# A change to a kernel

A Trainium2 kernel in raw Bass. Each change is traced through the code before it is run; then its result is given, and at the end why.

## The inputs

The reference program's inputs, by name, type and shape:

~~~text
x: float32 [512, 512]
src: int32 [8192]
dst: int32 [8192]
edge_attr_8: float32 [8192, 8]
L0_gnn_Wq: float32 [512, 512]
L0_gnn_bq: float32 [512]
L0_gnn_Wk: float32 [512, 512]
L0_gnn_bk: float32 [512]
L0_gnn_Wv: float32 [512, 512]
L0_gnn_bv: float32 [512]
L0_gnn_Wo: float32 [512, 512]
L0_gnn_bo: float32 [512]
L0_gnn_ln1_g: float32 [512]
L0_gnn_ln1_b: float32 [512]
L0_gnn_ln2_g: float32 [512]
L0_gnn_ln2_b: float32 [512]
L0_gnn_W1: float32 [512, 1024]
L0_gnn_b1: float32 [1024]
L0_gnn_W2: float32 [1024, 512]
L0_gnn_b2: float32 [512]
L1_gnn_W_l: float32 [512, 512]
L1_gnn_b_l: float32 [512]
L1_gnn_W_r: float32 [512, 512]
L1_gnn_gamma: float32 [512]
L1_gnn_beta: float32 [512]
L2_gnn_W1: float32 [512, 1024]
L2_gnn_b1: float32 [1024]
L2_gnn_W2: float32 [1024, 512]
L2_gnn_b2: float32 [512]
L3_gnn_eps: float32 []
L3_gnn_W1: float32 [512, 512]
L3_gnn_b1: float32 [512]
L3_gnn_W2: float32 [512, 512]
L3_gnn_b2: float32 [512]
L3_gnn_gamma: float32 [512]
L3_gnn_beta: float32 [512]
~~~

## The kernel

This version passes the check below. Parts that the changes do not touch are left out, as marked.

~~~python
# ... lines 1 to 3 stand in the diff
ALU = mybir.AluOpType
# ... lines 5 to 10 stand in the diff
U32 = mybir.dt.uint32
P = 128
N = 512
D = 512
F = 1024
H = 8
DH = D // H
E = 8192
NT = N // P
FT = F // P
ET = E // P
BS = 16
NB = N // BS
BT = 3
# ... lines 25 to 34 left out
TINY = 1e-37
COLS = {}
for _name, _tiles in (("bq", NT), ("bk", NT), ("ln1_g", NT), ("ln1_b", NT), ("ln2_g", NT), ("ln2_b", NT),
                      ("b1_0", FT), ("b_l", NT), ("gamma1", NT), ("beta1", NT), ("b1_2", FT), ("b1_3", NT)):
# ... lines 39 to 65 stand in the diff
        idx_src = sb("idx_src", [P, ET], I32)
        idx_dst = sb("idx_dst", [P, ET], I32)
        src_i = sb("src_i", [P, ET], I32)
        src_f = sb("src_f", [P, ET])
# ... lines 70 to 76 left out
        ident = sb("ident", [P, P])
        ident_b = sb("ident_b", [P, P], BF16)
        before = sb("before", [P, P])
        loop_i = sb("loop_i", [P, P])
# ... lines 81 to 95 left out
        gin_c = sb("gin_c", [P, 1])
# ... lines 97 to 102 left out
        dinv_c = sb("dinv_c", [P, NT])
# ... lines 104 to 115 left out
        c2 = wslot[:, 0, :, :]
# ... lines 117 to 120 left out
        rcnt_bc = wpart_f[:, 0:N]
        dinv_bc = wpart_f[:, N:2 * N]
        srec = z_sb[:, :, :].rearrange("p t n -> p (t n)")[:, GT * H:GT * (H + REC)].rearrange(
            "p (g r) -> p g r", r=REC)
        wide_b = wide[:, :, :].rearrange("p a n -> p (a n)").bitcast(BF16)
        w_ring = wide_b[:, 0:2 * BT * 3 * P].rearrange("p (s k c) -> p s k c", s=2 * BT, k=3)
        d_ring = wide_b[:, 2 * BT * 3 * P:2 * BT * (3 * P + N)].rearrange("p (s n) -> p s n", s=2 * BT)
        no_edge = wide_b[:, 0:NT * N].rearrange("p (t n) -> p t n", t=NT)
# ... lines 129 to 142 stand in the diff
        def rowp(name):
            return row_bc[:, ROWS.index(name), :]
        bank = [ctx.enter_context(nc.psum_tensor(f"bank{i}", [P, 512], F32)) for i in range(8)]
# ... lines 146 to 153 stand in the diff
            "rows_made", "tiles_made",
# ... lines 155 to 166 stand in the diff
            sp.wait_ge(S["bias_in"], 16)
            sp.dma_start(x_sb[:, :, :], k_major(x)).then_inc(S["x_in"], 16)
            sp.dma_start(wslot[:, 0, :, :], k_major(wq)).then_inc(S["wq_in"], 16)
            sp.dma_start(wslot[:, 1, :, :], k_major(wk)).then_inc(S["wk_in"], 16)
            sp.dma_start(wslot[:, 2, :, :], k_major(wv)).then_inc(S["wv_in"], 16)
            sp.dma_start(row_bc[:, 0, :], rows[0:1, :].partition_broadcast(P)).then_inc(S["bv_in"], 16)
            sp.wait_ge(S["empties"], 1)
            def clear():
                sp.dma_start(sorted_d[:, :].rearrange("(p s g) r -> p s (g r)", p=P, s=4),
                             empty.unsqueeze(1).broadcast_to([P, 4, GT * REC // 4])).then_inc(S["cleared"], 16)
            clear()
            sp.wait_ge(S["cleared"], 16)
            sp.sem_inc(S["table_ready"], 1)
            sp.dma_start(wslot[:, 3, :, :], k_major(wo)).then_inc(S["wo_in"], 16)
            sp.wait_ge(S["turned"], NT)
            sp.wait_ge(S["earlier_ready"], 1)
            rounds = sp.value_load(rounds_i[0:1, 0:1], min_val=1, max_val=E // CAP + 1)
            with nc.sync.Fori(0, rounds) as r:
                sp.wait_ge(S["round_built"], r + 1)
                sp.wait_ge(S["scattered"], 16 * ET * r + 16 * ET)
                sp.dma_start(srec.rearrange("p g r -> p (g r)"),
                             sorted_d[:, :].rearrange("(p g) r -> p (g r)", p=P)).then_inc(S["srec_in"], 16)
                sp.wait_ge(S["srec_in"], 16 * r + 16)
                clear()
                sp.wait_ge(S["cleared"], 16 * r + 32)
                sp.sem_inc(S["table_ready"], 1)
            sp.wait_ge(S["round_built"], rounds + 1)
            sp.wait_ge(S["b_ready"], rounds * NB + 2)
            for n in range(1, len(ROWS)):
# ... lines 196 to 211 stand in the diff
            sp.wait_ge(S["out_done"], 16 * NT)
        @block.gpsimd
        def _(pool):
            nc.gpsimd.memset(empty, -1.0).then_inc(S["empties"], 1)
            nc.gpsimd.iota(iota_i[:, :], [[1, N]], base=0, channel_multiplier=0).then_inc(S["pool_order"], 1)
            nc.gpsimd.memset(keep, 1.0).then_inc(S["kept"], 1)
            nc.gpsimd.memset(ident[:, :], 0.0).then_inc(S["pool_order"], 1)
            nc.gpsimd.memset(ones[:, :], 1.0).then_inc(S["pool_order"], 1)
            pool.wait_ge(S["pool_order"], 3)
            nc.gpsimd.affine_select(out=ident[:, :], in_=ident[:, :], compare_op=ALU.not_equal, fill=1.0,
                                    base=0, pattern=[[-1, P]], channel_multiplier=1).then_inc(S["consts"], 1)
            nc.gpsimd.affine_select(out=before[:, :], in_=ones[:, :], compare_op=ALU.is_gt, fill=0.0,
                                    base=0, pattern=[[1, P]], channel_multiplier=-1).then_inc(S["consts"], 1)
# ... lines 225 to 232 left out
            with nc.gpsimd.Fori(0, rounds) as r:
# ... lines 234 to 242 left out
                pool.sem_inc(S["rest_steps"], 1)
                def split(n, ins):
                    ins.then_inc(S["rest_steps"], 1)
                    pool.wait_ge(S["rest_steps"], r * 7 + 2 * n)
                    pool.sem_inc(S["rest_steps"], 1)
# ... lines 248 to 251 left out
                nc.gpsimd.tensor_tensor(wpart[:, f, 2, :], wrest[:, f, :], wpart[:, f, 1, :], ALU.subtract
                                        ).then_inc(S["rest_split"], 1)
                with nc.gpsimd.Fori(0, NB // 2) as i:
                    for u in range(2):
                        pool.wait_ge(S["b_out"], r * NB + i * 2 + (u + 3))
                        part = stage[:, u, :]
                        at = bass.ds(i * (2 * BS) + u * BS, BS)
                        nc.gpsimd.tensor_tensor(c2[:, :, at], c2[:, :, at],
                                                part[:, NT * P:].rearrange("p (t i) -> p t i", i=BS), ALU.add)
                        nc.gpsimd.tensor_tensor(big[:, :, at], big[:, :, at],
                                                part[:, 0:NT * P].rearrange("p (a i) -> p a i", i=BS), ALU.add
                                                ).then_inc(S["b_ready"], 1)
            pool.wait_ge(S["b_ready"], rounds * NB + 2)
            for h in range(H):
                for t in range(NT if h < H - 1 else NT // 2):
# ... lines 267 to 288 stand in the diff
            act.dma_start(idx_dst[:, :], dst.rearrange("(p t) -> p t", p=P)).then_inc(S["dst_in"], 16)
            act.dma_start(att_b[:, :, :], bias.rearrange("(p t) h -> p t h", p=P)).then_inc(S["bias_in"], 16)
            act.dma_start(col[:, :], cols).then_inc(S["cols_in"], 16)
            act.dma_start(gin_c[:, :], eps.rearrange("(a b) -> a b", a=1).partition_broadcast(P)
                          ).then_inc(S["eps_in"], 16)
            def ln_std(n, t):
                act.wait_ge(S["ln_var"], n * NT + t + 1)
                nc.scalar.activation(std[:, t:t + 1], mv[:, t, 1:2], ACT.Sqrt, bias=eps_c[:, 0:1]
                                     ).then_inc(S["ln_std"], 1)
            def ln_relu(n, to, done):
                for t in range(NT):
                    ln_std(n, t)
# ... lines 301 to 313 stand in the diff
            nc.scalar.activation(rec[:, :, 2:REC], att_b[:, :, :], ACT.Exp).then_inc(S["weights_exp"], 1)
            act.wait_ge(S["eps_column"], 1)
            ln_relu(0, h_sb, "h_ready")
            for t in range(NT):
                ln_std(1, t)
# ... lines 319 to 325 stand in the diff
                nc.scalar.activation(q_t[:, t, :], bank[4 + t][:, :], ACT.Identity, bias=bq8[:, t:t + 1],
                                     scale=DH ** -0.5).then_inc(S["q_ready"], 1)
            for t in range(NT):
                act.wait_ge(S["k_mm"], t + 1)
                nc.scalar.activation(k_t[:, t, :], bank[t][:, :], ACT.Identity, bias=colp("bk", t)
# ... lines 331 to 335 left out
            with nc.scalar.Fori(0, rounds) as r:
                with nc.scalar.Fori(0, NB // 2) as i:
                    for u in range(2):
# ... lines 339 to 341 left out
                        nc.scalar.copy(stage[:, u, 0:NT * P], bank[4 + u][:, :]).then_inc(S["b_out"], 1)
            def exps(h):
                for t in range(NT):
                    act.wait_ge(S["lowered"], h * NT + t + 1)
                    nc.scalar.activation(score[h % 3][:, t, :], score[h % 3][:, t, :], ACT.Exp
                                         ).then_inc(S["e_ready"], 1)
            for h in range(H):
                for t in range(NT):
                    act.wait_ge(S["st_mm"], h * NT + t + 1)
                    if h >= 3:
                        act.wait_ge(S["p_ready"], (h - 3) * NT + t + 1)
                    if h == 0:
                        act.wait_ge(S["b_ready"], rounds * NB + 2)
                    nc.scalar.copy(score[h % 3][:, t, :], bank[t][:, :]).then_inc(S["score_ready"], 1)
                if h == 0:
                    for t in range(NT):
                        act.wait_ge(S["c2_turned"], t + 1)
                        nc.scalar.copy(c1[:, t, :], bank[4 + t][:, :]).then_inc(S["c1_ready"], 1)
                if h >= 2:
                    exps(h - 2)
            exps(H - 2)
            exps(H - 1)
# ... lines 364 to 379 stand in the diff
                                     ).then_inc(S["lin1_ready"], 1)
                act.wait_ge(S["bn_var"], t + 1)
                nc.scalar.activation(std[:, t:t + 1], mv[:, t, 1:2], ACT.Sqrt, bias=eps_c[:, 0:1]
                                     ).then_inc(S["bn_std"], 1)
                act.wait_ge(S["bn_coef"], t + 1)
# ... lines 385 to 393 stand in the diff
                nc.scalar.activation(z_sb[:, t, :], bank[4 + t][:, :], ACT.Identity, scale=dinv_c[:, t:t + 1]
                                     ).then_inc(S["gcn2_ready"], 1)
# ... lines 396 to 405 stand in the diff
        @block.vector
        def _(dve):
            order = [0]
            def link(ins):
                order[0] += 1
                ins.then_inc(S["vector_order"], 1)
                dve.wait_ge(S["vector_order"], order[0])
            def mark(ins):
                order[0] += 1
# ... lines 415 to 420 stand in the diff
            def ln_coef(n, t, divided=False):
                c = slice(t, t + 1)
                dve.wait_ge(S["ln_std"], n * NT + t + 1)
                link(nc.vector.reciprocal(rstd[:, c], std[:, c]))
                if divided:
                    link(nc.vector.tensor_tensor(rstd[:, c], rstd[:, c], dinv_c[:, c], ALU.mult))
                nc.vector.scalar_tensor_tensor(out=shift[:, c], in0=mv[:, t, 0:1], scalar=-1.0, in1=rstd[:, c],
                                               op0=ALU.mult, op1=ALU.mult).then_inc(S["ln_coef"], 1)
            def ln_plain(n, t, source):
                dve.wait_ge(S["ln_coef"], n * NT + t + 1)
                nc.vector.tensor_scalar(z_sb[:, t, :], source[:, t, :], rstd[:, t:t + 1], shift[:, t:t + 1],
                                        ALU.mult, ALU.add).then_inc(S["z_ready"], 1)
# ... lines 433 to 474 left out
            def make_rows(base):
                at = [0]
# ... lines 477 to 510 left out
            half = NT * H // 2
# ... lines 512 to 565 left out
            nc.vector.tensor_reduce(deg[:, :], c2, AX.X, ALU.add).then_inc(S["deg_ready"], 1)
# ... lines 567 to 602 left out
            for n in range(H + 3):
# ... lines 604 to 609 left out
                if n == H + 1:
                    for t in range(NT // 2, NT):
                        dve.wait_ge(S["e_ready"], (H - 1) * NT + t + 1)
                        p = big[:, t * H + H - 1, :]
                        nc.vector.tensor_tensor(p, score[(H - 1) % 3][:, t, :], p, ALU.mult
                                                ).then_inc(S["last_p_ready"], 1)
                if n == H + 2:
                    dve.wait_ge(S["deg_mm"], 1)
                    nc.vector.tensor_copy(dinv_bc[:, :], bank[0][:, :]).then_inc(S["deg_ready"], 1)
# ... lines 619 to 624 left out
            settle()
            for t in range(NT):
                dve.wait_ge(S["wo_mm"], t + 1)
                link(nc.vector.tensor_tensor(h_sb[:, t, :], bank[4 + t][:, :], h_sb[:, t, :], ALU.add))
                moments(t, h_sb, "ln_var")
# ... lines 630 to 658 stand in the diff
                moments(t, z_sb, "bn_var")
                dve.wait_ge(S["bn_std"], t + 1)
                link(nc.vector.reciprocal(rstd[:, c], std[:, c]))
                link(nc.vector.tensor_tensor(rstd[:, c], rstd[:, c], colp("gamma1", t), ALU.mult))
                link(nc.vector.scalar_tensor_tensor(out=shift[:, c], in0=mv[:, t, 0:1], scalar=-1.0,
# ... lines 664 to 692 stand in the diff
                link(nc.vector.tensor_tensor(h_sb[:, t, :], bank[4 + t][:, :], rowp("b2_3"), ALU.add))
                moments(t, h_sb, "ln_var")
                dve.wait_ge(S["ln_var"], 6 * NT + t + 1)
                mark(nc.vector.scalar_tensor_tensor(out=z_sb[:, t, :], in0=h_sb[:, t, :], scalar=mv[:, t, 0:1],
                                                    in1=rowp("gamma3"), op0=ALU.subtract, op1=ALU.mult))
# ... lines 698 to 703 left out
        def _(pe):
            def tile(ap, t):
                return ap[:, t * P:(t + 1) * P]
            def turn(source, first, done):
                for c in range(NT):
                    for t in range(NT):
                        last = nc.tensor.transpose(tile(bank[first + c], t), tile(source[:, t, :], c), ident[:, :])
                    last.then_inc(S[done], 1)
            def turn_by_row(source, first, ready, base, done):
                for t in range(NT):
                    pe.wait_ge(S[ready], base + t + 1)
                    for c in range(NT):
# ... lines 716 to 729 stand in the diff
                        if ready and m == 0:
                            pe.wait_ge(S[ready], base + k + 1)
                        last = nc.tensor.matmul(bank[b][:, :], tile(a, m), r, start=(k == 0),
                                                stop=(k == len(lhs) - 1))
                    last.then_inc(S[done], 1)
            def ks(a, n=NT):
                return [a[:, k, :] for k in range(n)]
            lo, hi = (0, 1, 2, 3), (4, 5, 6, 7)
# ... lines 738 to 744 left out
            pe.wait_ge(S["wq_in"], 16)
            pe.wait_ge(S["earlier_ready"], 1)
            product(hi, ks(wslot[:, 0, :, :]), ks(t_sb), "q_mm", "t_ready")
            pe.wait_ge(S["wk_in"], 16)
            product(lo, ks(wslot[:, 1, :, :]), ks(t_sb), "k_mm")
            pe.wait_ge(S["wv_in"], 16)
# ... lines 751 to 755 left out
            with nc.tensor.Fori(0, rounds) as r:
                with nc.tensor.Fori(0, NB // 2) as i:
                    for u in range(2):
                        pe.wait_ge(S["b_out"], r * NB + i * 2 + (u + 1))
                        for q in range(BT):
                            slot = u * BT + q
                            pe.wait_ge(S["wd_ready"], r * GT + i * (2 * BT) + (slot + 1))
                            for j in range(NT):
                                to = tile(d_ring[:, slot, :], j)
# ... lines 765 to 768 left out
                                last = nc.tensor.matmul(bank[6 + u][:, j * BS:(j + 1) * BS], to, own_hot[:, bass.ds(i * (2 * BT) + slot, 1), :],
# ... lines 770 to 786 left out
            def peaks_turned(h):
# ... lines 788 to 792 left out
                for t in range(NT):
                    last = nc.tensor.transpose(tile(bank[4], t), tile(peak[:, 2 * (h % 2), :], t), ident[:, :])
# ... lines 795 to 801 left out
            def weighted(h):
# ... lines 803 to 807 left out
                for m in range(NT):
                    o = bank[6 + h % 2][:, m * (DH + 1):(m + 1) * (DH + 1)]
                    for t in range(NT):
                        last = nc.tensor.matmul(o, tile(big[:, t * H + h, :], m), v_sb[:, t, h, :],
                                                start=(t == 0), stop=(t == NT - 1))
                last.then_inc(S["pv_mm"], 1)
            for n in range(H + 3):
# ... lines 815 to 822 left out
                if n == H + 1:
                    pe.wait_ge(S["score_ready"], H * NT)
                    for k in range(NT):
                        last = nc.tensor.matmul(bank[0][:, :], ones[:, :], c1[:, k, :], start=(k == 0),
                                                stop=(k == NT - 1))
                    last.then_inc(S["deg_mm"], 1)
            pe.wait_ge(S["deg_ready"], 2)
            pe.wait_ge(S["att_ready"], H)
            turn(z_sb, 0, "turned")
# ... lines 832 to 848 stand in the diff
                    last = nc.tensor.transpose(tile(bank[4 + c], t), tile(bn_t[:, t, :], c), ident[:, :])
# ... lines 850 to 873 stand in the diff
    from concourse.bass_utils import run_bass_kernel_spmd
    def as_cols(*vectors):
        return np.ascontiguousarray(np.concatenate([np.asarray(v).reshape(-1, P) for v in vectors]).T)
# ... lines 877 to 901 left out
~~~

## The check

Each version is built for the chip and then run in the instruction-level simulator with its race detector on. The run must end, and the outputs must be finite and agree with the reference within bounds. A version can fail by a data race, a semaphore race, a deadlock, NaN or inf, wrong values, a read of memory that it has not written, or a refusal by the build. The simulator fills memory that was never written with NaN and refuses most reads of bytes that still belong to an earlier tile.

## Change 1, to the kernel above

~~~diff
--- before.py
+++ after.py
@@ -1,3 +1,4 @@
+from collections import namedtuple
 from contextlib import ExitStack
 import concourse.bass as bass
 from concourse import mybir
@@ -5,6 +6,7 @@
 ACT = mybir.ActivationFunctionType
 AX = mybir.AxisListType
 F32 = mybir.dt.float32
+F32R = mybir.dt.float32r
 BF16 = mybir.dt.bfloat16
 F16 = mybir.dt.float16
 I32 = mybir.dt.int32
@@ -39,27 +41,32 @@
     COLS[_name] = (sum(t for _, t in COLS.values()), _tiles)
 N_COLS = sum(t for _, t in COLS.values())
 ROWS = ("bv", "bo", "b2_0", "b2_2", "b2_3", "gamma3", "beta3")
+Place = namedtuple("Place", ("full", "rounded"))
 def gnn_kernel(nc, x, src, dst, bias, eps, cols, rows, wq, wk, wv, wo, w1_0, w2_0,
                wl_t, wr_t, w1_2, w2_2, w1_3t, w2_3t, out):
     ctx = ExitStack()
     with ctx:
         def sb(name, shape, dt=F32):
             return ctx.enter_context(nc.sbuf_tensor(name, shape, dt))
+        def sb_rounded(name, shape):
+            at = nc.sbuf_base
+            assert at % 32 == 0
+            return sb(name, shape), nc.alloc_sbuf_tensor_at(name + "_rounded", shape, F32R, offset=at)
         def sem(name):
             return ctx.enter_context(nc.semaphore(name))
         def k_major(w):
             return w.rearrange("(k p) n -> p k n", p=P)
         x_sb = sb("x_sb", [P, NT, D])
-        h_sb = sb("h_sb", [P, NT, D])
-        z_sb = sb("z_sb", [P, NT, D])
-        t_sb = sb("t_sb", [P, NT, N])
-        q_t = sb("q_t", [P, NT, N])
-        k_t = sb("k_t", [P, NT, N])
-        v_sb = sb("v_sb", [P, NT, H, DH + 1])
+        h_sb, h_sb_r = sb_rounded("h_sb", [P, NT, D])
+        z_sb, z_sb_r = sb_rounded("z_sb", [P, NT, D])
+        t_sb, t_sb_r = sb_rounded("t_sb", [P, NT, N])
+        q_t, q_t_r = sb_rounded("q_t", [P, NT, N])
+        k_t, k_t_r = sb_rounded("k_t", [P, NT, N])
+        v_sb, v_sb_r = sb_rounded("v_sb", [P, NT, H, DH + 1])
         c1 = sb("c1", [P, NT, N])
-        wide = sb("wide", [P, FT, N])
-        big = sb("big", [P, NT * H, N])
-        wslot = sb("wslot", [P, 4, NT, D])
+        wide, wide_r = sb_rounded("wide", [P, FT, N])
+        big, big_r = sb_rounded("big", [P, NT * H, N])
+        wslot, wslot_r = sb_rounded("wslot", [P, 4, NT, D])
         row_bc = sb("row_bc", [P, len(ROWS), D])
         col = sb("col", [P, N_COLS])
         bq8 = sb("bq8", [P, NT])
@@ -129,14 +136,24 @@
         peak = wide[:, 2:6, :]
         diag = wide[:, 6:8, :].rearrange("p s (t c) -> p s t c", t=NT)
         score = [t_sb, wslot[:, 1, :, :], wslot[:, 2, :, :]]
-        w1_0s = big[:, 0:8, :].rearrange("p (k a) n -> p k (a n)", a=2)
-        w2_0s = big[:, 8:16, :]
-        wl_s, wr_s = big[:, 16:20, :], big[:, 20:24, :]
-        w1_3s, w2_3s = big[:, 24:28, :], big[:, 28:32, :]
         bn_t = wide[:, NT:, :]
-        w1_2s = wslot[:, 0:2, :, :].rearrange("p s (k a) n -> p (s k) (a n)", a=2)
-        w2_2s = wslot[:, 2:4, :, :].rearrange("p s k n -> p (s k) n")
-        c1_loop, c2_loop = q_t, k_t
+        def both(view, full, rounded):
+            return Place(view(full), view(rounded))
+        h_at = both(lambda a: a[:, :, :], h_sb, h_sb_r)
+        z_at = both(lambda a: a[:, :, :], z_sb, z_sb_r)
+        t_at = both(lambda a: a[:, :, :], t_sb, t_sb_r)
+        spare_at = both(lambda a: a[:, :, :, :].rearrange("p t h d -> p (t h d)")[:, 0:NT * D].rearrange(
+            "p (t n) -> p t n", t=NT), v_sb, v_sb_r)
+        t_lo = both(lambda a: a[:, 3, :, :], wslot, wslot_r)
+        wide_at = both(lambda a: a[:, :, :], wide, wide_r)
+        wide_lo = both(lambda a: a[:, 1:3, :, :].rearrange("p s t n -> p (s t) n"), wslot, wslot_r)
+        c1_hi, c1_lo = both(lambda a: a[:, :, :], q_t, q_t_r), both(lambda a: a[:, :, :], k_t, k_t_r)
+        c2_hi = both(lambda a: a[:, NT:, :], wide, wide_r)
+        c2_lo = both(lambda a: a[:, 0, :, :], wslot, wslot_r)
+        def unit(n):
+            return both(lambda a: a[:, n * FT:(n + 1) * FT, :], big, big_r)
+        weights = {"w1_0": (unit(0), unit(1)), "w2_0": (unit(2), unit(3)), "w_lr": (unit(0), unit(1)),
+                   "w1_2": (unit(2), unit(3)), "w2_2": (unit(0), unit(1)), "w_3": (unit(2), unit(3))}
         def colp(name, t):
             a, _ = COLS[name]
             return col[:, a + t:a + t + 1]
@@ -146,8 +163,11 @@
         sorted_d = nc.dram_tensor("sorted_records", [GT * P, REC], F32)
         S = {name: sem(name) for name in (
             "x_in", "src_in", "dst_in", "bias_in", "cols_in", "rows_in", "eps_in",
-            "wq_in", "wk_in", "wv_in", "wo_in", "w1_0_in", "w2_0_in", "wl_in", "wr_in",
-            "w1_2_in", "w2_2_in", "w1_3_in", "w2_3_in", "srec_in", "cleared", "scattered", "out_done",
+            "wq_in", "wk_in", "wv_in", "wo_in",
+            "w1_0_in", "w1_0_hi", "w1_0_lo", "w2_0_in", "w2_0_hi", "w2_0_lo", "w_lr_in", "w_lr_hi", "w_lr_lo",
+            "w1_2_in", "w1_2_hi", "w1_2_lo", "w2_2_in", "w2_2_hi", "w2_2_lo", "w_3_in", "w_3_hi", "w_3_lo",
+            "hi_ready", "lo_ready", "mean_lo", "base_ready", "rcnt_ready", "dinv_ready", "mean_c1_ready",
+            "gcn_c1_ready", "c2_hi_ready", "mean_ready", "srec_in", "cleared", "scattered", "out_done",
             "vector_order", "scalar_order", "pool_order",
             "consts", "kept", "eps_column", "bias_col", "empties", "ln_var", "ln_std", "ln_coef", "h_ready", "z_ready",
             "edge_sums", "edge_bases", "bias_top", "bias_top_all", "bias_low", "rec_ready", "weights_exp",
@@ -155,12 +175,18 @@
             "turned", "t_ready", "q_mm", "q_ready", "k_mm", "k_ready", "v_mm", "v_ready",
             "c1_ready", "no_edge_ready", "bv_in", "earlier_ready", "index_steps", "split_steps", "round_built", "table_ready", "scatter_open", "b_out", "row_moved",
             "peak_steps", "peaks", "peak_mm", "diag_steps", "diag_ready", "floor_mm", "lowered", "wd_ready", "wd_used", "b_mm", "b_ready",
-            "st_mm", "score_ready", "e_ready", "p_ready", "last_p_ready", "rest_steps", "rest_split", "pv_mm", "att_ready", "bigfree", "wslotfree",
+            "st_mm", "score_ready", "e_ready", "p_ready", "last_p_ready", "rest_steps", "rest_split", "pv_mm", "att_ready",
             "wo_mm", "x1h_ready", "ff1_mm", "ff1_ready", "ff2_mm",
-            "deg_mm", "deg_std", "deg_ready", "c1i_ready", "loop_steps", "c2_turned", "c2_ready", "h_base",
+            "deg_mm", "deg_std", "deg_ready", "loop_steps", "c2_turned", "c2_ready", "h_base",
             "agg1_mm", "agg1_ready", "lin1_mm", "lin1_ready", "bn_var", "bn_std", "bn_coef", "bn_ready",
             "back_mm", "y_ready", "agg2_mm", "agg2_ready", "gcn1_mm", "gcn1_ready", "gcn2_mm", "gcn2_ready",
             "agg2b_mm", "agg3_mm", "agg3_ready", "gin1_mm", "gin1_ready", "gin2_mm", "out_ready")}
+        parts_at = {}
+        for name, tiles in (("ff_in", NT), ("ff_mid", FT), ("h1", NT), ("mean", NT), ("h1_t", NT), ("y", NT),
+                            ("gcn_in", NT), ("gcn_mid", FT), ("gcn_out", NT), ("h3", NT), ("gin_in", NT),
+                            ("gin_mid", NT)):
+            parts_at[name] = parts_at.get("end", 0)
+            parts_at["end"] = parts_at[name] + tiles
         block = ctx.enter_context(nc.Block())
         @block.sync
         def _(sp):
@@ -196,16 +222,25 @@
                 sp.dma_start(row_bc[:, n, :], rows[n:n + 1, :].partition_broadcast(P)
                              ).then_inc(S["rows_in"], 16)
             sp.wait_ge(S["pv_mm"], H)
-            sp.dma_start(w1_0s, k_major(w1_0)).then_inc(S["w1_0_in"], 16)
-            sp.dma_start(w2_0s, k_major(w2_0)).then_inc(S["w2_0_in"], 16)
-            sp.dma_start(wl_s, k_major(wl_t)).then_inc(S["wl_in"], 16)
-            sp.dma_start(wr_s, k_major(wr_t)).then_inc(S["wr_in"], 16)
-            sp.dma_start(w1_3s, k_major(w1_3t)).then_inc(S["w1_3_in"], 16)
-            sp.dma_start(w2_3s, k_major(w2_3t)).then_inc(S["w2_3_in"], 16)
-            sp.wait_ge(S["c2_ready"], NT)
-            sp.dma_start(w1_2s, k_major(w1_2)).then_inc(S["w1_2_in"], 16)
-            sp.wait_ge(S["wo_mm"], NT)
-            sp.dma_start(w2_2s, k_major(w2_2)).then_inc(S["w2_2_in"], 16)
+            def load(name, matrix, half=None):
+                to = weights[name][0].full
+                if half is not None:
+                    to = to[:, half * NT:(half + 1) * NT, :]
+                elif matrix.shape[1] == F:
+                    to = to.rearrange("p (k a) n -> p k (a n)", a=2)
+                sp.dma_start(to, k_major(matrix)).then_inc(S[name + "_in"], 16)
+            load("w1_0", w1_0)
+            load("w2_0", w2_0)
+            sp.wait_ge(S["ff1_mm"], FT)
+            load("w_lr", wl_t, 0)
+            load("w_lr", wr_t, 1)
+            sp.wait_ge(S["ff2_mm"], NT)
+            load("w1_2", w1_2)
+            sp.wait_ge(S["lin1_mm"], NT)
+            load("w2_2", w2_2)
+            sp.wait_ge(S["gcn1_mm"], FT)
+            load("w_3", w1_3t, 0)
+            load("w_3", w2_3t, 1)
             for t in range(NT):
                 sp.wait_ge(S["out_ready"], t + 1)
                 sp.dma_start(out[t * P:(t + 1) * P, :], z_sb[:, t, :]).then_inc(S["out_done"], 16)
@@ -267,22 +302,61 @@
                     pool.wait_ge(S["e_ready"], h * NT + t + 1)
                     p = big[:, t * H + h, :]
                     nc.gpsimd.tensor_tensor(p, score[h % 3][:, t, :], p, ALU.mult).then_inc(S["p_ready"], 1)
+            order = [0]
+            def link(ins):
+                order[0] += 1
+                ins.then_inc(S["loop_steps"], 1)
+                pool.wait_ge(S["loop_steps"], order[0])
+            def weight_lo(name, loaded=16):
+                lo, hi = weights[name]
+                for q in range(4):
+                    part = slice(q * FT // 4, (q + 1) * FT // 4)
+                    pool.wait_ge(S[name + "_hi"], q + 1)
+                    nc.gpsimd.tensor_tensor(lo.rounded[:, part, :], lo.full[:, part, :], hi.rounded[:, part, :].bitcast(F32),
+                                            ALU.subtract).then_inc(S[name + "_lo"], 1)
+            def c1_parts(row, done):
+                for t in range(NT):
+                    link(nc.gpsimd.tensor_tensor(c1_lo.full[:, t, :], c1[:, t, :], row[:, :], ALU.mult))
+                    link(nc.gpsimd.tensor_scalar(c1_hi.rounded[:, t, :], c1_lo.full[:, t, :], 1.0, None, ALU.mult))
+                    nc.gpsimd.tensor_tensor(c1_lo.rounded[:, t, :], c1_lo.full[:, t, :], c1_hi.rounded[:, t, :].bitcast(F32),
+                                            ALU.subtract).then_inc(S[done], 1)
             pool.wait_ge(S["eps_in"], 16)
-            nc.gpsimd.tensor_scalar(gin_c[:, :], gin_c[:, :], 1.0, None, ALU.add).then_inc(S["loop_steps"], 1)
+            link(nc.gpsimd.tensor_scalar(gin_c[:, :], gin_c[:, :], 1.0, None, ALU.add))
+            link(nc.gpsimd.tensor_scalar(loop_i[:, :], ident[:, :], gin_c[:, 0:1], None, ALU.mult))
+            pool.wait_ge(S["c1_ready"], NT)
+            for t in range(NT):
+                d = slice(t * P, (t + 1) * P)
+                nc.gpsimd.tensor_tensor(c2[:, t, d], c2[:, t, d], loop_i[:, :], ALU.add
+                                        ).then_inc(S["c2_ready"], 1)
+            weight_lo("w1_0")
+            pool.wait_ge(S["z_ready"], 2 * NT)
+            for t in range(NT):
+                link(nc.gpsimd.tensor_tensor(h_sb[:, t, :], h_sb[:, t, :], rowp("b2_0"), ALU.add))
+                nc.gpsimd.tensor_tensor(h_sb[:, t, :], h_sb[:, t, :], x_sb[:, t, :], ALU.add
+                                        ).then_inc(S["base_ready"], 1)
+            weight_lo("w2_0")
             pool.wait_ge(S["st_mm"], H * NT)
-            pool.wait_ge(S["loop_steps"], 1)
-            nc.gpsimd.tensor_scalar(loop_i[:, :], ident[:, :], gin_c[:, 0:1], None, ALU.mult
-                                    ).then_inc(S["loop_steps"], 1)
-            nc.gpsimd.tensor_copy(c2_loop[:, :, :], c2).then_inc(S["loop_steps"], 1)
-            pool.wait_ge(S["c1_ready"], NT)
-            nc.gpsimd.tensor_copy(c1_loop[:, :, :], c1[:, :, :]).then_inc(S["loop_steps"], 1)
-            pool.wait_ge(S["loop_steps"], 4)
+            pool.wait_ge(S["rcnt_ready"], 1)
+            c1_parts(rcnt_bc, "mean_c1_ready")
+            weight_lo("w_lr")
+            for t in range(NT):
+                pool.wait_ge(S["hi_ready"], parts_at["mean"] + t + 1)
+                nc.gpsimd.tensor_tensor(wide_lo.rounded[:, t, :], wide_lo.full[:, t, :],
+                                        wide_at.rounded[:, t, :].bitcast(F32),
+                                        ALU.subtract).then_inc(S["mean_lo"], 1)
+            pool.wait_ge(S["agg1_mm"], NT)
             for t in range(NT):
                 d = slice(t * P, (t + 1) * P)
-                nc.gpsimd.tensor_tensor(c2_loop[:, t, d], c2_loop[:, t, d], loop_i[:, :], ALU.add
+                link(nc.gpsimd.tensor_tensor(c1[:, t, d], c1[:, t, d], ident[:, :], ALU.add))
+            pool.wait_ge(S["dinv_ready"], 2)
+            c1_parts(dinv_bc, "gcn_c1_ready")
+            weight_lo("w1_2")
+            weight_lo("w2_2")
+            weight_lo("w_3")
+            pool.wait_ge(S["c2_hi_ready"], NT)
+            for t in range(NT):
+                nc.gpsimd.tensor_tensor(c2_lo.rounded[:, t, :], c2[:, t, :], c2_hi.rounded[:, t, :].bitcast(F32), ALU.subtract
                                         ).then_inc(S["c2_ready"], 1)
-                nc.gpsimd.tensor_tensor(c1_loop[:, t, d], c1_loop[:, t, d], ident[:, :], ALU.add
-                                        ).then_inc(S["c1i_ready"], 1)
         @block.scalar
         def _(act):
             act.dma_start(idx_src[:, :], src.rearrange("(p t) -> p t", p=P)).then_inc(S["src_in"], 16)
@@ -301,13 +375,17 @@
                     act.wait_ge(S["ln_coef"], n * NT + t + 1)
                     nc.scalar.activation(to[:, t, :], x_sb[:, t, :], ACT.Relu, bias=shift[:, t:t + 1],
                                          scale=rstd[:, t:t + 1]).then_inc(S[done], 1)
-            def to_t(done, banks, gain=None, offset=None):
+            def weight_hi(name, q):
+                part = slice(q * FT // 4, (q + 1) * FT // 4)
+                lo, hi = weights[name]
+                nc.scalar.copy(hi.rounded[:, part, :], lo.full[:, part, :]).then_inc(S[name + "_hi"], 1)
+            def to_t(done, banks, to=t_sb, gain=None, offset=None):
                 for t in range(NT):
                     act.wait_ge(S["turned"], done + t + 1)
                     kw = {}
                     if gain:
                         kw = dict(bias=colp(offset, t), scale=colp(gain, t))
-                    nc.scalar.activation(t_sb[:, t, :], bank[banks + t][:, :], ACT.Identity, **kw
+                    nc.scalar.activation(to[:, t, :], bank[banks + t][:, :], ACT.Identity, **kw
                                          ).then_inc(S["t_ready"], 1)
             act.wait_ge(S["bias_low"], 1)
             act.wait_ge(S["empties"], 1)
@@ -319,7 +397,7 @@
             act.wait_ge(S["cols_in"], 16)
             nc.scalar.mul(bq8[:, :], col[:, COLS["bq"][0]:COLS["bq"][0] + NT], DH ** -0.5
                           ).then_inc(S["scalar_order"], 1)
-            to_t(0, 0, "ln1_g", "ln1_b")
+            to_t(0, 0, t_sb, "ln1_g", "ln1_b")
             act.wait_ge(S["scalar_order"], 1)
             for t in range(NT):
                 act.wait_ge(S["q_mm"], t + 1)
@@ -364,16 +442,28 @@
             to_t(NT, 0)
             for t in range(NT):
                 ln_std(2, t)
+                if t == 0:
+                    act.wait_ge(S["w1_0_in"], 16)
+                    weight_hi("w1_0", 0)
+                if t < NT - 1:
+                    weight_hi("w1_0", t + 1)
             nc.scalar.activation(dinv_c[:, :], deg[:, :], ACT.Sqrt, bias=1.0).then_inc(S["deg_std"], 1)
-            to_t(2 * NT, 0, "ln2_g", "ln2_b")
+            to_t(2 * NT, 0, t_lo.full, "ln2_g", "ln2_b")
             act.wait_ge(S["deg_ready"], 3)
             nc.scalar.activation(dinv_bc[:, :], dinv_bc[:, :], ACT.Sqrt, bias=1.0).then_inc(S["deg_std"], 1)
             for f in range(FT):
                 act.wait_ge(S["ff1_mm"], f + 1)
-                nc.scalar.activation(wide[:, f, :], bank[(4 + f) % 8][:, :], ACT.Silu, bias=colp("b1_0", f)
+                nc.scalar.activation(wide_lo.full[:, f, :], bank[(4 + f) % 8][:, :], ACT.Silu, bias=colp("b1_0", f)
                                      ).then_inc(S["ff1_ready"], 1)
+                if f == 0:
+                    act.wait_ge(S["w2_0_in"], 16)
+                if f < 4:
+                    weight_hi("w2_0", f)
             ln_relu(3, h_sb, "h_ready")
-            to_t(3 * NT, 4)
+            for t in range(NT):
+                act.wait_ge(S["agg1_mm"], t + 1)
+                nc.scalar.copy(wide_lo.full[:, t, :], bank[t][:, :]).then_inc(S["mean_ready"], 1)
+            to_t(3 * NT, 4, t_lo.full)
             for t in range(NT):
                 act.wait_ge(S["lin1_mm"], t + 1)
                 nc.scalar.activation(z_sb[:, t, :], bank[t][:, :], ACT.Identity, bias=colp("b_l", t)
@@ -385,9 +475,12 @@
                 nc.scalar.activation(bn_t[:, t, :], z_sb[:, t, :], ACT.Relu, bias=shift[:, t:t + 1],
                                      scale=rstd[:, t:t + 1]).then_inc(S["bn_ready"], 1)
             ln_relu(4, z_sb, "y_ready")
+            for t in range(NT):
+                act.wait_ge(S["agg2_mm"], t + 1)
+                nc.scalar.copy(t_lo.full[:, t, :], bank[t][:, :]).then_inc(S["agg2_ready"], 1)
             for f in range(FT):
                 act.wait_ge(S["gcn1_mm"], f + 1)
-                nc.scalar.activation(wide[:, f, :], bank[(4 + f) % 8][:, :], ACT.Relu, bias=colp("b1_2", f)
+                nc.scalar.activation(wide_lo.full[:, f, :], bank[(4 + f) % 8][:, :], ACT.Relu, bias=colp("b1_2", f)
                                      ).then_inc(S["gcn1_ready"], 1)
             for t in range(NT):
                 act.wait_ge(S["gcn2_mm"], t + 1)
@@ -396,10 +489,10 @@
             ln_relu(5, h_sb, "h_ready")
             for t in range(NT):
                 act.wait_ge(S["agg3_mm"], t + 1)
-                nc.scalar.copy(t_sb[:, t, :], bank[4 + t][:, :]).then_inc(S["agg3_ready"], 1)
+                nc.scalar.copy(z_sb[:, t, :], bank[4 + t][:, :]).then_inc(S["agg3_ready"], 1)
             for t in range(NT):
                 act.wait_ge(S["gin1_mm"], t + 1)
-                nc.scalar.activation(wide[:, t, :], bank[t][:, :], ACT.Relu, bias=colp("b1_3", t)
+                nc.scalar.activation(wide_lo.full[:, t, :], bank[t][:, :], ACT.Relu, bias=colp("b1_3", t)
                                      ).then_inc(S["gin1_ready"], 1)
             for t in range(NT):
                 ln_std(6, t)
@@ -415,6 +508,23 @@
                 ins.then_inc(S["vector_order"], 1)
             def settle():
                 dve.wait_ge(S["vector_order"], order[0])
+            split_tiles = [0]
+            def split_hi(name, t, whole, hi):
+                assert split_tiles[0] == parts_at[name] + t
+                split_tiles[0] += 1
+                nc.vector.tensor_copy(hi.rounded[:, t, :], whole.full[:, t, :]).then_inc(S["hi_ready"], 1)
+            def split_lo(name, t, whole, hi, lo=None):
+                dve.wait_ge(S["hi_ready"], parts_at[name] + t + 1)
+                to = whole if lo is None else lo
+                nc.vector.tensor_tensor(to.rounded[:, t, :], whole.full[:, t, :], hi.rounded[:, t, :].bitcast(F32), ALU.subtract
+                                        ).then_inc(S["lo_ready"], 1)
+            def weight_hi(name, loaded=16):
+                lo, hi = weights[name]
+                dve.wait_ge(S[name + "_in"], loaded)
+                for q in range(4):
+                    part = slice(q * FT // 4, (q + 1) * FT // 4)
+                    nc.vector.tensor_copy(hi.rounded[:, part, :], lo.full[:, part, :]
+                                          ).then_inc(S[name + "_hi"], 1)
             def moments(t, source, done):
                 link(nc.vector.bn_stats(stats[:, t, :], source[:, t, :]))
                 nc.vector.bn_aggr(mv[:, t, :], stats[:, t, :]).then_inc(S[done], 1)
@@ -630,29 +740,42 @@
                 ln_coef(2, t)
                 ln_plain(2, t, h_sb)
             for t in range(NT):
-                link(nc.vector.tensor_tensor(h_sb[:, t, :], h_sb[:, t, :], rowp("b2_0"), ALU.add))
-                mark(nc.vector.tensor_tensor(h_sb[:, t, :], h_sb[:, t, :], x_sb[:, t, :], ALU.add))
+                dve.wait_ge(S["t_ready"], 2 * NT + t + 1)
+                split_hi("ff_in", t, t_lo, t_at)
+                split_lo("ff_in", t, t_lo, t_at)
             dve.wait_ge(S["deg_ready"], 2)
             nc.vector.tensor_single_scalar(rcnt_bc[:, :], dinv_bc[:, :], 1.0, ALU.max).then_inc(S["deg_ready"], 1)
             dve.wait_ge(S["deg_ready"], 3)
-            link(nc.vector.reciprocal(rcnt_bc[:, :], rcnt_bc[:, :]))
+            nc.vector.reciprocal(rcnt_bc[:, :], rcnt_bc[:, :]).then_inc(S["rcnt_ready"], 1)
+            for f in range(FT):
+                dve.wait_ge(S["ff1_ready"], f + 1)
+                split_hi("ff_mid", f, wide_lo, wide_at)
+                split_lo("ff_mid", f, wide_lo, wide_at)
             dve.wait_ge(S["deg_std"], 2)
-            mark(nc.vector.reciprocal(dinv_bc[:, :], dinv_bc[:, :]))
-            mark(nc.vector.reciprocal(dinv_c[:, :], dinv_c[:, :]))
-            settle()
-            for t in range(NT):
+            nc.vector.reciprocal(dinv_bc[:, :], dinv_bc[:, :]).then_inc(S["dinv_ready"], 1)
+            nc.vector.reciprocal(dinv_c[:, :], dinv_c[:, :]).then_inc(S["dinv_ready"], 1)
+            for t in range(NT):
+                dve.wait_ge(S["base_ready"], t + 1)
                 dve.wait_ge(S["ff2_mm"], t + 1)
                 link(nc.vector.tensor_tensor(x_sb[:, t, :], bank[4 + t][:, :], h_sb[:, t, :], ALU.add))
                 moments(t, x_sb, "ln_var")
                 ln_coef(3, t)
-            for t in range(NT):
-                dve.wait_ge(S["agg1_mm"], t + 1)
-                nc.vector.tensor_tensor(wide[:, t, :], bank[t][:, :], rcnt_bc[:, :], ALU.mult
-                                        ).then_inc(S["agg1_ready"], 1)
-            dve.wait_ge(S["h_ready"], 2 * NT)
+                dve.wait_ge(S["h_ready"], NT + t + 1)
+                split_hi("h1", t, h_at, z_at)
+                split_lo("h1", t, h_at, z_at, spare_at)
+                if t == NT - 2:
+                    weight_hi("w_lr", 32)
+            for t in range(NT):
+                dve.wait_ge(S["mean_ready"], t + 1)
+                split_hi("mean", t, wide_lo, wide_at)
+            for t in range(NT):
+                dve.wait_ge(S["t_ready"], 3 * NT + t + 1)
+                split_hi("h1_t", t, t_lo, t_at)
+                split_lo("h1_t", t, t_lo, t_at)
             for t in range(NT):
                 mark(nc.vector.tensor_tensor(x_sb[:, t, :], x_sb[:, t, :], h_sb[:, t, :], ALU.add))
             settle()
+            weight_hi("w1_2")
             for t in range(NT):
                 c = slice(t, t + 1)
                 dve.wait_ge(S["lin1_ready"], t + 1)
@@ -664,29 +787,56 @@
                                                     in1=rstd[:, c], op0=ALU.mult, op1=ALU.mult))
                 nc.vector.tensor_tensor(shift[:, c], shift[:, c], colp("beta1", t), ALU.add
                                         ).then_inc(S["bn_coef"], 1)
-            for t in range(NT + 1):
+            for t in range(NT + 2):
                 if t < NT:
                     dve.wait_ge(S["back_mm"], t + 1)
                     link(nc.vector.tensor_tensor(x_sb[:, t, :], bank[4 + t][:, :], x_sb[:, t, :], ALU.add))
                     moments(t, x_sb, "ln_var")
-                if t >= 1:
+                if 1 <= t < NT + 1:
                     ln_coef(4, t - 1, divided=True)
-            for t in range(NT):
-                dve.wait_ge(S["agg2_mm"], t + 1)
-                nc.vector.tensor_tensor(t_sb[:, t, :], bank[t][:, :], dinv_bc[:, :], ALU.mult
-                                        ).then_inc(S["agg2_ready"], 1)
+                if t >= 2:
+                    dve.wait_ge(S["y_ready"], t - 1)
+                    split_hi("y", t - 2, z_at, spare_at)
+                    split_lo("y", t - 2, z_at, spare_at)
+            for t in range(NT):
+                dve.wait_ge(S["agg2_ready"], t + 1)
+                split_hi("gcn_in", t, t_lo, t_at)
+                split_lo("gcn_in", t, t_lo, t_at)
+            weight_hi("w2_2")
+            for f in range(FT):
+                dve.wait_ge(S["gcn1_ready"], f + 1)
+                split_hi("gcn_mid", f, wide_lo, wide_at)
+                split_lo("gcn_mid", f, wide_lo, wide_at)
+            weight_hi("w_3", 32)
+            for t in range(NT):
+                dve.wait_ge(S["gcn2_ready"], t + 1)
+                split_hi("gcn_out", t, z_at, spare_at)
+                split_lo("gcn_out", t, z_at, spare_at)
+            dve.wait_ge(S["c2_ready"], NT)
+            for t in range(NT):
+                nc.vector.tensor_copy(c2_hi.rounded[:, t, :], c2[:, t, :]).then_inc(S["c2_hi_ready"], 1)
             for t in range(NT):
                 dve.wait_ge(S["agg2b_mm"], t + 1)
-                link(nc.vector.scalar_tensor_tensor(out=h_sb[:, t, :], in0=bank[t][:, :], scalar=dinv_c[:, t:t + 1],
-                                                    in1=rowp("b2_2"), op0=ALU.mult, op1=ALU.add))
+                link(nc.vector.tensor_tensor(h_sb[:, t, :], bank[t][:, :], rowp("b2_2"), ALU.add))
                 link(nc.vector.scalar_tensor_tensor(out=x_sb[:, t, :], in0=h_sb[:, t, :], scalar=0.0,
                                                     in1=x_sb[:, t, :], op0=ALU.max, op1=ALU.add))
                 moments(t, x_sb, "ln_var")
                 ln_coef(5, t)
+                dve.wait_ge(S["h_ready"], 2 * NT + t + 1)
+                split_hi("h3", t, h_at, t_at)
+                split_lo("h3", t, h_at, t_at)
             dve.wait_ge(S["h_ready"], 3 * NT)
             for t in range(NT):
                 mark(nc.vector.tensor_tensor(x_sb[:, t, :], x_sb[:, t, :], rowp("beta3"), ALU.add))
             settle()
+            for t in range(NT):
+                dve.wait_ge(S["agg3_ready"], t + 1)
+                split_hi("gin_in", t, z_at, spare_at)
+                split_lo("gin_in", t, z_at, spare_at)
+            for t in range(NT):
+                dve.wait_ge(S["gin1_ready"], t + 1)
+                split_hi("gin_mid", t, wide_lo, wide_at)
+                split_lo("gin_mid", t, wide_lo, wide_at)
             for t in range(NT):
                 c = slice(t, t + 1)
                 dve.wait_ge(S["gin2_mm"], t + 1)
@@ -716,14 +866,43 @@
                         last = nc.tensor.transpose(tile(bank[first + c], t), tile(source[:, t, :], c), ident[:, :])
                         if t == NT - 1:
                             last.then_inc(S[done], 1)
-            def product_by_row(banks, lhs, rhs, ready, base, done):
+            def halves(hi, lo, n=NT):
+                return [(hi.rounded[:, k, :], lo.rounded[:, k, :]) for k in range(n)]
+            def reads(name, n=NT, lo_ready="lo_ready"):
+                at = parts_at[name]
+                return [(at + k + 1, lo_ready, at + k + 1 - (at if lo_ready != "lo_ready" else 0)) for k in range(n)]
+            def product_by_row(banks, lhs, rhs, ready, done):
                 for k, (a, r) in enumerate(zip(lhs, rhs)):
-                    pe.wait_ge(S[ready], base + k + 1)
+                    pe.wait_ge(S["hi_ready"], ready[k][0])
                     for m, b in enumerate(banks):
-                        last = nc.tensor.matmul(bank[b][:, :], tile(a, m), r, start=(k == 0),
+                        nc.tensor.matmul(bank[b][:, :], tile(a[0], m), r[0], start=(k == 0), stop=False)
+                    pe.wait_ge(S[ready[k][1]], ready[k][2])
+                    for m, b in enumerate(banks):
+                        nc.tensor.matmul(bank[b][:, :], tile(a[0], m), r[1], start=False, stop=False)
+                        last = nc.tensor.matmul(bank[b][:, :], tile(a[1], m), r[0], start=False,
                                                 stop=(k == len(lhs) - 1))
                         if k == len(lhs) - 1:
                             last.then_inc(S[done], 1)
+            def product_in_parts(banks, lhs, rhs, ready, done):
+                for m, b in enumerate(banks):
+                    for k, (a, r) in enumerate(zip(lhs, rhs)):
+                        if ready and m == 0:
+                            pe.wait_ge(S["hi_ready"], ready[k][0])
+                        nc.tensor.matmul(bank[b][:, :], tile(a[0], m), r[0], start=(k == 0), stop=False)
+                    for k, (a, r) in enumerate(zip(lhs, rhs)):
+                        if ready and m == 0:
+                            pe.wait_ge(S[ready[k][1]], ready[k][2])
+                        nc.tensor.matmul(bank[b][:, :], tile(a[0], m), r[1], start=False, stop=False)
+                        last = nc.tensor.matmul(bank[b][:, :], tile(a[1], m), r[0], start=False,
+                                                stop=(k == len(lhs) - 1))
+                    last.then_inc(S[done], 1)
+            def weight(name, n=FT):
+                pe.wait_ge(S[name + "_hi"], 4)
+                pe.wait_ge(S[name + "_lo"], 4)
+                lo, hi = weights[name]
+                if n == NT:
+                    lo, hi = (Place(*(v.rearrange("p (k a) n -> p k (a n)", a=2) for v in a)) for a in (lo, hi))
+                return halves(hi, lo, n)
             def product(banks, lhs, rhs, done, ready=None, base=0):
                 for m, b in enumerate(banks):
                     for k, (a, r) in enumerate(zip(lhs, rhs)):
@@ -832,17 +1011,13 @@
             pe.wait_ge(S["wo_in"], 16)
             product(hi, ks(t_sb), ks(wslot[:, 3, :, :]), "wo_mm", "t_ready", NT)
             turn_by_row(z_sb, 0, "z_ready", NT, "turned")
-            pe.wait_ge(S["w1_0_in"], 16)
-            product(hi + lo, ks(w1_0s), ks(t_sb), "ff1_mm", "t_ready", 2 * NT)
-            pe.wait_ge(S["w2_0_in"], 16)
-            product(hi, ks(wide, FT), ks(w2_0s, FT), "ff2_mm", "ff1_ready")
-            product_by_row(lo, ks(h_sb), ks(c1), "h_ready", NT, "agg1_mm")
+            product_in_parts(hi + lo, weight("w1_0", NT), halves(t_at, t_lo), reads("ff_in"), "ff1_mm")
+            product_in_parts(hi, halves(wide_at, wide_lo, FT), weight("w2_0"), reads("ff_mid", FT), "ff2_mm")
+            pe.wait_ge(S["mean_c1_ready"], NT)
+            product_by_row(lo, halves(z_at, spare_at), halves(c1_hi, c1_lo), reads("h1"), "agg1_mm")
             pe.wait_ge(S["ln_coef"], 4 * NT)
             turn(h_sb, 4, "turned")
-            pe.wait_ge(S["agg1_ready"], NT)
-            pe.wait_ge(S["t_ready"], 4 * NT)
-            pe.wait_ge(S["wl_in"], 16)
-            pe.wait_ge(S["wr_in"], 16)
+            w_lr = weight("w_lr")
             def back(t):
                 pe.wait_ge(S["bn_ready"], t + 1)
                 for c in range(NT):
@@ -850,24 +1025,25 @@
                     if t == NT - 1:
                         last.then_inc(S["back_mm"], 1)
             for m in range(NT):
-                product([m], [a[:, m * P:(m + 1) * P] for a in ks(wl_s) + ks(wr_s)], ks(wide) + ks(t_sb), "lin1_mm")
+                if m == 0:
+                    pe.wait_ge(S["mean_ready"], NT)
+                product_in_parts([m], [(tile(a, m), tile(b, m)) for a, b in w_lr],
+                                 halves(wide_at, wide_lo) + halves(t_at, t_lo),
+                                 reads("mean", NT, "mean_lo") + reads("h1_t") if m == 0 else None, "lin1_mm")
                 if m >= 1:
                     back(m - 1)
             back(NT - 1)
-            pe.wait_ge(S["c1i_ready"], NT)
-            product_by_row(lo, ks(z_sb), ks(c1_loop), "y_ready", 0, "agg2_mm")
-            pe.wait_ge(S["w1_2_in"], 16)
-            pe.wait_ge(S["agg2_ready"], NT)
-            product(hi + lo, ks(w1_2s), ks(t_sb), "gcn1_mm")
-            pe.wait_ge(S["w2_2_in"], 16)
-            product(hi, ks(wide, FT), ks(w2_2s, FT), "gcn2_mm", "gcn1_ready")
-            product(lo, ks(c1_loop), ks(z_sb), "agg2b_mm", "gcn2_ready")
-            pe.wait_ge(S["c2_ready"], NT)
-            product_by_row(hi, ks(h_sb), ks(c2_loop), "h_ready", 2 * NT, "agg3_mm")
-            pe.wait_ge(S["w1_3_in"], 16)
-            product(lo, ks(w1_3s), ks(t_sb), "gin1_mm", "agg3_ready")
-            pe.wait_ge(S["w2_3_in"], 16)
-            product(hi, ks(wide), ks(w2_3s), "gin2_mm", "gin1_ready")
+            pe.wait_ge(S["gcn_c1_ready"], NT)
+            product_by_row(lo, halves(spare_at, z_at), halves(c1_hi, c1_lo), reads("y"), "agg2_mm")
+            product_in_parts(hi + lo, weight("w1_2", NT), halves(t_at, t_lo), reads("gcn_in"), "gcn1_mm")
+            product_in_parts(hi, halves(wide_at, wide_lo, FT), weight("w2_2"), reads("gcn_mid", FT), "gcn2_mm")
+            product_in_parts(lo, halves(c1_hi, c1_lo), halves(spare_at, z_at), reads("gcn_out"), "agg2b_mm")
+            pe.wait_ge(S["c2_hi_ready"], NT)
+            pe.wait_ge(S["c2_ready"], 2 * NT)
+            product_by_row(hi, halves(t_at, h_at), halves(c2_hi, c2_lo), reads("h3"), "agg3_mm")
+            w_3 = weight("w_3")
+            product_in_parts(lo, w_3[:NT], halves(spare_at, z_at), reads("gin_in"), "gin1_mm")
+            product_in_parts(hi, halves(wide_at, wide_lo), w_3[NT:], reads("gin_mid"), "gin2_mm")
 def kernel(**inputs):
     import numpy as np
     import concourse.bacc as bacc
~~~

### Trace

1. Hunks in order.
- Imports: `namedtuple`, `F32R`, `Place`.
- Buffers: `sb_rounded` gives `h_sb`, `z_sb`, `t_sb`, `q_t`, `k_t`, `v_sb`, `wide`, `big`, `wslot` a second name in F32R at the same address.
- Views: `t_lo` is wslot 3, `wide_lo` is wslot 1:3, `c1_hi`/`c1_lo` are `q_t`/`k_t`, `c2_hi` is wide 4:8, `c2_lo` is wslot 0, `spare_at` is the first 2048 elements of `v_sb`, weights are 8-tile units of `big`.
- Semaphores: `_in/_hi/_lo` per weight, `hi_ready`, `lo_ready`, `mean_lo` and others; table `parts_at`.
- Sync queue: weight loads staged behind `pv_mm`, `ff1_mm`, `ff2_mm`, `lin1_mm`, `gcn1_mm`.
- Pool: `weight_lo`, `c1_parts`, the h base sums, the low part of the mean, the low part of c2.
- Scalar: `weight_hi`, new targets `t_lo.full` and `wide_lo.full`, copies for agg1, agg2, agg3.
- Vector: `split_hi`, `split_lo`, `weight_hi`.
- PE: products in three terms, waiting through `reads`.

2. Sizes. The F32R names are placed at existing offsets, so they add no bytes. `v_sb` holds 4*8*65 = 2080 elements per partition and the spare view takes 2048. `wide_lo` is 2*4 = 8 tiles, equal to FT. These close.

3. Are weights overwritten while still read? `w1_0` uses units 0 and 1, `w2_0` units 2 and 3, loaded after `sp.wait_ge(S["pv_mm"], H)`. `w_lr` goes to unit 0 after `ff1_mm` 8, and its hi part to unit 1 after `w_lr_in` 32. `w1_2` waits `ff2_mm` 4, `w2_2` waits `lin1_mm` 4, `w_3` waits `gcn1_mm` 8. Each load waits for the previous reader of that unit. In `weight_lo`, q = 0 covers tiles 0:2, q = 1 tiles 2:4, q = 3 tiles 6:8, each behind `_hi` q+1, so the in-place subtraction follows the hi copy. This closes.

4. Feed-forward. Does ff1 overwrite unread banks? `reads("ff_in")` for m = 0 waits `hi_ready` 1..4. Those follow `t_ready` 9..12, by which time banks 0 to 3 are read, and the vector engine has read banks 4 to 7 for `wo_mm`. Scalar writes `wide_lo.full[:, f]` from bank (4+f)%8, vector splits it, and ff2 waits `hi_ready` 5..12 and `lo_ready` 5..12. At m = 0, bank 4 is restarted after `ff1_ready` 1, and bank 5 only after all eight tiles. This closes.

5. Are the deg and dinv chains cyclic? Vector raises `deg_ready` to 3 before waiting on `ff1_ready`; scalar waits `deg_ready` 3, takes the Sqrt, then runs its ff1 loop. Vector waits `deg_std` 2 after that loop. No cycle. Pool waits `rcnt_ready` 1 and `dinv_ready` 2, both raised by vector.

6. Does the base sum race? Pool waits `z_ready` 8 before changing `h_sb`, and `ln_plain(2, ...)` reads `h_sb` before that count. Vector waits `base_ready` t+1 before it reads `h_sb` and overwrites `x_sb`. This closes.

7. h1 and agg1. With NT = 4 and FT = 8, `parts_at` is ff_in 0, ff_mid 4, h1 12, mean 16, h1_t 20, y 24. `reads("h1")` gives `lo_ready` 13, 14, 15, 16. Increments of `lo_ready` up to there: 4 for ff_in, 8 for ff_mid, 4 for h1, total 16. The waits are met. PE also needs `mean_c1_ready` 4, which `c1_parts` raises once per tile. agg1 runs.

8. The mean. Scalar copies banks 0 to 3 to `wide_lo.full` after `agg1_mm` t+1. Vector then executes only
`split_hi("mean", t, wide_lo, wide_at)`,
taking `hi_ready` to 17..20. The low half is done by Pool with `.then_inc(S["mean_lo"], 1)`. So `lo_ready` stays at 16. Pool has finished `c1_parts` and `weight_lo("w_lr")`, whose hi copies came from vector at t == NT - 2; no cycle there. Do the PE counts follow? For the mean, `reads("mean", NT, "mean_lo")` yields third entries at+k+1-at = 1..4 on `mean_lo`, which Pool meets.

9. Does `lo_ready` then match for h1_t? Vector runs `split_hi("h1_t", ...)`, `hi_ready` 21..24, and `split_lo("h1_t", ...)`, which raises `lo_ready` from 16 to 17, 18, 19, 20. `reads("h1_t")` uses the default `lo_ready` and returns `at + k + 1` with at = 20, so the waits are 21, 22, 23, 24. The table advanced `parts_at["end"]` by four for the mean, yet no `lo_ready` increment belongs to it. The shortfall is exactly 4.

10. Is the wait really issued? For m == 0 the call passes `reads("mean", NT, "mean_lo") + reads("h1_t")`. In `product_in_parts` with banks `[0]`, the inner m is 0 and ready is set. The hi pass waits `hi_ready` 17..24, all met. The lo pass at k = 0..3 waits `mean_lo` 1..4, met. At k = 4 it runs `pe.wait_ge(S["lo_ready"], 21)` while the count stops at 20.

11. Can a later increment release it? The next `split_lo` is "y". Before it, vector waits `lin1_ready` t+1, which scalar raises after `lin1_mm` t+1, which PE raises only at the end of the product now blocked. `lo_ready` is a new name, so no unchanged left-out line increments it, and `split_lo` is its only incrementer, once per call. `x_sb` additions and `weight_hi("w1_2")` on vector do not touch it. PE waits at 21, scalar waits on `lin1_mm` 1, vector on `lin1_ready` 1, Pool at `w2_2_hi`, sync on `lin1_mm` 4. The cycle is closed on every schedule.

12. Remaining places. `dinv_c` is written and later read on vector with no direct wait on `dinv_ready`, but `link` waits on several later vector instructions lie between. The Trainium skill's "VectorE: DVE Perf Modes" warns about a consecutive read-after-write with no semaphore and says that a semaphore or an intervening op removes it; both intervene here. c2: `c2_ready` 4, `c2_hi_ready` 4, `c2_ready` 8 are consistent. Matmul operands pair F32R with F32R, and Pool never touches PSUM. The same offset of 4 would hit y, gcn_in and every later stage.

13. Weighing. The only certain fault is the `lo_ready` count, off by NT from the first h1_t wait on. No operand fault or unordered access was found ahead of it. A builder refusal of the overlaid F32R tensors is the main alternative, and nothing printed supports it. The forecast is that PE stops in the first lin1 product and the run hangs.

Verdict before the run: it deadlocks (chance of passing: 3 in 100).

### Result

The version deadlocked.

~~~text
DeadlockException: Deadlock detected!
simulate(): machine quiescent with 76 timeline(s) still parked — deadlock:
  core 0 I-132: parked on SemWait { wait: SyncWait { sync_type: semaphore, id: 218, ant_name: Some("lin1_mm"), wait_mode: sem_ge_imm, wait_value: Some(4), wait_reg: None }, receive_overhead_ns: 0 }
  core 0 I-1867: parked on SemWait { wait: SyncWait { sync_type: semaphore, id: 219, ant_name: Some("lin1_ready"), wait_mode: sem_ge_imm, wait_value: Some(1), wait_reg: None }, receive_overhead_ns: 7 }
  core 0 I-3228: parked on SemWait { wait: SyncWait { sync_type: semaphore, id: 130, ant_name: Some("lo_ready"), wait_mode: sem_ge_imm, wait_value: Some(21), wait_reg: None }, receive_overhead_ns: 29 }
[cut]
~~~

## Trying a fix

Step 9 found it and step 10 placed it: the cut message shows PE's `lo_ready` wait for 21 and scalar's `lin1_ready` wait for 1. `reads` must subtract the NT low parts that `mean_lo` counts, for `h1_t` and every later name, leaving `hi_ready` unchanged.

~~~diff
--- before.py
+++ after.py
@@ -871,5 +871,8 @@
             def reads(name, n=NT, lo_ready="lo_ready"):
                 at = parts_at[name]
-                return [(at + k + 1, lo_ready, at + k + 1 - (at if lo_ready != "lo_ready" else 0)) for k in range(n)]
+                low = at - (NT if at > parts_at["mean"] else 0)
+                if lo_ready != "lo_ready":
+                    low = 0
+                return [(at + k + 1, lo_ready, low + k + 1) for k in range(n)]
             def product_by_row(banks, lhs, rhs, ready, done):
                 for k, (a, r) in enumerate(zip(lhs, rhs)):
~~~

The `h1_t` waits become 17 to 20, exactly the counts its `split_lo` calls supply, and `y` through `gin_mid` shift by the same four. The mean keeps `mean_lo` 1 to 4, and earlier names keep their counts. No buffer or increment changes. The remaining risk is a race or an accuracy fault in the stages that the deadlock hid, above all the vector read of `dinv_c` without a direct wait. Chance of passing: 80 in 100.

The patched version passed the check.

The run confirms that the later `lo_ready` waits are met once each is lowered by four, and that no race or accuracy fault followed in the simulator; the patched version was not run on a chip. The patch cures the fault and gives up no overlap or part of the change. No other printed place needs mending. The try's "scalar's `lin1_ready` wait for 1" is wrong: `dve.wait_ge(S["lin1_ready"], t + 1)` is vector's wait, and scalar raises that semaphore.

## Why change 1 failed

The rule comes from the code: a `wait_ge` above every reachable count never passes. The Trainium skill's "Debugging Trainium Hangs" names unsatisfiable semaphore waits as a cause of hangs, so a chip would hang too (not run). The kernel before the change has no `lo_ready`; before the lin1 products its PE waited on `agg1_ready` for NT and on `t_ready` for `4 * NT`.

The trace in hindsight. Steps 9, 10 and 11 decided it, and they hold. Step 11 rests partly on left-out lines; its inference holds because `lo_ready` is new in the diff and they are unchanged. The result settles that the build accepts the overlaid F32R tensors, the doubt in step 13. The closures in step 12 for stages after lin1 were not reached by the failing run; the patched version, which leaves those lines unchanged, supports them in the simulator only. The trace named no separate second fault.

To carry over. When waits on two semaphores are computed from one table of offsets, sum the actual increments of each semaphore per stage; a stage that raises only one of them shifts every later threshold of the other.
